# A change to a kernel

A Trainium2 kernel in raw Bass. Each change is traced through the code before it is run; then its result is given, and at the end why.

## The inputs

From the reference program:

~~~python
kernel_name = 'mk_gnn_ffn_d2_gnn_r16_5592f5'
~~~

The reference program's inputs, by name, type and shape:

~~~text
x: float32 [3125, 256]
src: int32 [103125]
dst: int32 [103125]
L0_gnn_W: float32 [4, 64, 256]
L0_gnn_att: float32 [4, 128]
L0_ffn_sW1: float32 [256, 256]
L0_ffn_sb1: float32 [256]
L0_ffn_sW2: float32 [256, 128]
L0_ffn_sb2: float32 [128]
L0_ffn_sW3: float32 [128, 256]
L0_ffn_sb3: float32 [256]
L0_ffn_eW1: float32 [4, 256, 128]
L0_ffn_eb1: float32 [4, 128]
L0_ffn_eW2: float32 [4, 128, 64]
L0_ffn_eb2: float32 [4, 64]
L0_ffn_eW3: float32 [4, 64, 256]
L0_ffn_eb3: float32 [4, 256]
L0_ffn_gW: float32 [256, 4]
L0_ffn_gb: float32 [4]
L1_gnn_W1: float32 [256, 256]
L1_gnn_b1: float32 [256]
L1_gnn_W2: float32 [256, 256]
L1_gnn_b2: float32 [256]
L1_gnn_a: float32 [1]
L1_ffn_attention_mask: float32 [8, 1, 1, 256]
L1_ffn_wr: float32 [256, 1]
L1_ffn_br: float32 [1]
L1_ffn_w1: float32 [256, 1024]
L1_ffn_b1: float32 [1024]
L1_ffn_w2: float32 [1024, 256]
L1_ffn_b2: float32 [256]
~~~

## The kernel

This version passes the check below. Parts that the changes do not touch are left out, as marked.

~~~python
import concourse.bass as bass
from concourse import mybir
from contextlib import ExitStack, contextmanager
import itertools
FP32 = mybir.dt.float32
BF16 = mybir.dt.bfloat16
FP32R = mybir.dt.float32r
I32 = mybir.dt.int32
ALU = mybir.AluOpType
ACT = mybir.ActivationFunctionType
AXX = mybir.AxisListType.X
N = 3125
# ... lines 13 to 15 left out
F = 256
KF = F // 128
HEADS = 4
# ... lines 19 to 24 left out
WIN = 256
# ... lines 26 to 35 left out
QB = U * P
# ... lines 37 to 110 left out
def normalize_batch(v, X, H, MV, rstd, i, hready, t_ready, dve, first):
    for u in range(U):
# ... lines 113 to 115 left out
        v.tensor_scalar(H[:, u, :], X[:, bass.ds(t, 1), :].rearrange("p a f -> p (a f)"),
                        MV[:, bass.ds(t, 1), 0:1].rearrange("p a b -> p (a b)"),
                        rstd[:, bass.ds(t, 1)], ALU.subtract, ALU.mult).then_inc(hready, 1)
# ... lines 119 to 146 left out
def edges_and_projection_phase(k):
# ... lines 148 to 152 left out
    with scope(nc, k) as (sb, pb, sem):
# ... lines 154 to 205 left out
        lo = sb("lo", [P, U, WIN], BF16)
# ... lines 207 to 227 left out
        with nc.Block() as block:
# ... lines 229 to 288 left out
            def _(dve):
# ... lines 290 to 297 left out
                def normalize(i):
# ... lines 299 to 301 left out
                    for t in range(i * U, (i + 1) * U):
                        v.tensor_scalar(X[:, t, :], X[:, t, :], mv[:, t, 0:1], rstd[:, t:t + 1], ALU.subtract, ALU.mult).then_inc(h_ready, 1)
# ... lines 304 to 345 left out
                cut_keys(nc, v, low, win, rel, rq_i, rq_f, rq, lo)
                v.nop().then_inc(cut_ready, 1)
                v.tensor_scalar(short[:, :], thr[:, 1, :], float(N), None, ALU.mult)
                v.tensor_tensor(out=more[:, :], in0=base2[:, 1, :], in1=base2[:, 0, :], op=ALU.subtract)
# ... lines 350 to 447 left out
            def _(pe):
# ... lines 449 to 495 left out
                transpose_cuts(t_, k, rq, lo, ps_q, ps_l).then_inc(cut_psum, 1)
# ... lines 497 to 506 left out
def cut_keys(nc, v, low, win, rel, rq_i, rq_f, rq, lo):
# ... lines 508 to 515 left out
    v.scalar_tensor_tensor(out=lo[:, :, :], in0=rq_f[:, :, :], scalar=-float(P), in1=rel[:, :, :], op0=ALU.mult, op1=ALU.add)
    v.tensor_scalar(rq[:, :, :], rq_f[:, :, :], -1.0, float(P), ALU.max, ALU.min)
    v.drain()
def transpose_cuts(t_, k, rq, lo, ps_q, ps_l):
    for j in range(U):
        for c in range(2):
            n = 2 * j + c
            for cut, ps in ((rq, ps_q), (lo, ps_l)):
# ... lines 524 to 573 left out
def count_phase(k):
    nc = k.nc
    v, a, t_ = nc.vector, nc.scalar, nc.tensor
    with scope(nc, k) as (sb, pb, sem):
# ... lines 578 to 580 left out
        blk = [k.blk, k.kinds_mem[:, 0:T * QB].rearrange("p (t d) -> p t d", t=T)]
# ... lines 582 to 601 left out
        with nc.Block() as block:
# ... lines 603 to 608 left out
            def _(dve):
                top_b = k.top[:, :].unsqueeze(1).to_broadcast([P, T, HEADS])
                v.tensor_tensor(out=src_exp[:, :, :, 0], in0=k.es[:, :, :], in1=top_b, op=ALU.subtract)
# ... lines 612 to 619 left out
                v.tensor_tensor(out=k.dst_exp[:, :, :, 0], in0=u_dst[:, :, :], in1=m_dst[:, :, :], op=ALU.subtract)
                v.tensor_tensor(out=k.dst_exp[:, :, :, 1], in0=k.dst_exp[:, :, :, 1], in1=m_dst[:, :, :], op=ALU.subtract)
# ... lines 622 to 648 left out
                for m in range(EARLY):
# ... lines 650 to 652 left out
                    lower_kinds(k, m).then_inc(k.kinds_done, GROUPS[m][1])
                v.drain()
            @block.scalar
            def _(act):
# ... lines 657 to 661 left out
                def hist_out(j, w, u):
                    act.wait_ge(hist_done, U * (U * j + w) + u + 1)
                    for b, groups in enumerate(HB):
                        n = len(groups) * G
                        last = a.activation(
                            blk[j % 2][:, :, bass.ds(w * P + u * G * U + groups[0] * G, n)],
# ... lines 668 to 738 left out
            def _(sp):
# ... lines 740 to 744 left out
                for j in range(U - 1):
                    sp.wait_ge(blk_done, U * U * (j + 1) + U)
                    sp.wait_ge(blk_stored, 32 * j + 64)
                    for lo_, hi_ in SPLIT:
                        sp.dma_start(k.counts[:, j * QB:(j + 1) * QB].rearrange("(t p) d -> p t d", p=P)[lo_:hi_],
                                     blk[j % 2][lo_:hi_, :, :]).then_inc(blk_stored, 16)
# ... lines 751 to 759 left out
def more_windows_phase(k, r):
    nc = k.nc
    v, t_, g = nc.vector, nc.tensor, nc.gpsimd
    with scope(nc) as (sb, pb, sem):
# ... lines 764 to 769 left out
        rq, lo = (k.kinds_mem[:, (8 + c) * keys:(9 + c) * keys].rearrange("p (u w) -> p u w", u=U) for c in range(2))
# ... lines 771 to 773 left out
        with nc.Block() as block:
# ... lines 775 to 785 left out
            def _(dve):
# ... lines 787 to 792 left out
                cut_keys(nc, v, low, win, rel, rq_i, rq_f, rq, lo)
# ... lines 794 to 799 left out
            def _(pe):
                pe.wait_ge(cut_ready, 1)
                transpose_cuts(t_, k, rq, lo, ps_q, ps_l).then_inc(cut_psum, 1)
def store_last_block(k, sp):
    for lo_, hi_ in SPLIT:
        sp.dma_start(k.counts[:, (U - 1) * QB:N].rearrange("(t p) d -> p t d", p=P)[lo_:hi_],
                     k.blk[lo_:hi_, :, :]).then_inc(k.blk_stored, 16)
# ... lines 807 to 831 left out
def more_counts_phase(k):
    nc = k.nc
    v, t_ = nc.vector, nc.tensor
    with scope(nc) as (sb, pb, sem):
# ... lines 836 to 843 left out
        with nc.Block() as block:
# ... lines 845 to 856 left out
            def _(dve):
                with dve.Fori(0, T) as i:
# ... lines 859 to 876 left out
                    v.tensor_tensor(out=low[:, :, :], in0=acc[:, :, :], in1=high[:, :, :], op=ALU.subtract)
# ... lines 878 to 948 left out
def gat_attend_phase(k, name, planes):
# ... lines 950 to 955 left out
    with scope(nc) as (sb, pb, sem):
# ... lines 957 to 977 left out
        with nc.Block() as block:
# ... lines 979 to 994 left out
            def _(dve):
# ... lines 996 to 1005 left out
                v.tensor_tensor(out=rows[:, 0, :, :].rearrange("p h t -> p t h"), in0=k.ed[:, :, :], in1=ec[:, :, :], op=ALU.subtract)
                v.scalar_tensor_tensor(out=rows[:, 1, :, :].rearrange("p h t -> p t h"), in0=k.ed[:, :, :], scalar=0.01,
                                       in1=ec[:, :, :], op0=ALU.mult, op1=ALU.subtract)
# ... lines 1009 to 1066 left out
                with act.Fori(1, HEADS) as h:
                    head(h, False)
                head_sums(HEADS - 1)
            @block.tensor
            def _(pe):
                pe.wait_ge(rows_ready, 1)
                for j in range(2):
                    t_.transpose(ps[0:HEADS * T, j, 0:P], rows[:, j, :, :].rearrange("p h t -> p (h t)"), k.ident[0:P, 0:P])
                t_.drain().then_inc(rows_psum, 1)
                def back(h, r):
                    pe.wait_ge(head_out, NC * (h + 1) + NC)
                    if r > 0:
                        pe.wait_ge(back_out, NR * h + r)
                    for s in range(min(7, T - 7 * r)):
                        t = 7 * r + s
                        last = t_.transpose(ps_t[0:P, s * D1:(s + 1) * D1], sums[:, t * P:(t + 1) * P], k.ident[0:D1, 0:D1])
                    last.then_inc(back_psum, 1)
                def head(h, first):
                    for t in range(TT):
                        pe.wait_ge(w_done, TT * h + t + 1)
                        if first and t == 0:
                            pe.wait_ge(rowsT_ready, 1)
                        for c in range(NC):
                            n = min(512, N - 512 * c)
                            if t == 0:
                                pe.wait_ge(head_out, NC * h + c + 1)
                            last = t_.matmul(ps[0:D1, c, 0:n], zt[:, t % RC, :], e1[:, t % R1, 512 * c:512 * c + n],
                                             start=(t == 0), stop=(t == TT - 1))
                        last.then_inc(pv_done, 1)
                        if not first and t >= 2 and t % 2 == 0 and (t - 2) // 2 < NR:
                            back(h - 1, (t - 2) // 2)
                head(0, True)
                with pe.Fori(1, HEADS) as h:
                    head(h, False)
                for r in range(NR):
                    back(HEADS - 1, r)
def gat_finish_phase(k):
    nc = k.nc
    v = nc.vector
    with scope(nc) as (sb, pb, sem):
        den = sb("den", [P, HEADS, T], FP32)
        st = sb("fin_bn_st", [P, U, 6], FP32)
        mv = sb("fin_bn_mv", [P, U, 2], FP32)
        x_in = sem("x_in_again")
        with nc.Block() as block:
            @block.sync
            def _(sp):
                sp.dma_start(k.X[:, :, :], k.x.rearrange("(t p) f -> p t f", p=P)).then_inc(x_in, 16)
            @block.vector
            def _(dve):
                v.tensor_scalar(den[:, :, :], k.acc[:, :, :, DH], 1e-16, None, ALU.max)
                v.drain()
                v.reciprocal(den[:, :, :], den[:, :, :])
                v.drain()
                for h in range(HEADS):
                    v.tensor_tensor(out=k.acc[:, h, :, 0:DH], in0=k.acc[:, h, :, 0:DH],
                                    in1=den[:, h, :].unsqueeze(2).to_broadcast([P, T, DH]), op=ALU.mult)
                v.drain()
                dve.wait_ge(x_in, 16)
                for h in range(HEADS):
                    v.tensor_tensor(out=k.X[:, :, h * DH:(h + 1) * DH], in0=k.X[:, :, h * DH:(h + 1) * DH],
                                    in1=k.acc[:, h, :, 0:DH], op=ALU.add)
                v.drain()
                layernorm_stats(nc, dve, v, k.X, st, mv, k.MV)
                v.memset(k.num[:, :, :, :], 0.0)
                v.drain()
GROUPS = ((0, 4), (4, 4), (8, 4), (12, 4), (16, 4), (20, 5))
RING = 3
SLOTS = 13
KINDS = SLOTS * 2 * QB + 4 * U * W3 + 10
EARLY = 2
def slots_of(m):
    first = 4 * (m % RING)
    return first, first + GROUPS[m][1]
def kinds_of(k):
    return k.kinds_mem[:, 0:SLOTS * 2 * QB].rearrange("p (s e d) -> p s e d", s=SLOTS, e=2)
def mask_tile(k, h, t, slot):
    return k.nc.scalar.activation(kinds_of(k)[:, slot, 0, :], k.ed_b[:, h, :], ACT.Relu, scale=MASK_SCALE, bias=k.es_mask[:, t, h:h + 1])
def upper_kinds(k, m):
    t0, n = GROUPS[m]
# ... lines 1147 to 1157 stand in the diff
    v.drain()
    v.reciprocal(k.den[:, :, :, :], k.den[:, :, :, :])
    v.drain()
    v.tensor_tensor(out=k.num[:, :, :, 0:DH], in0=k.num[:, :, :, 0:DH], in1=k.den[:, :, :, :].to_broadcast([P, HEADS, U, DH]), op=ALU.mult)
    v.drain()
def add_heads(v, k, block):
    x = k.X[:, bass.ds(U * block, U), :].rearrange("p u (h d) -> p h u d", h=HEADS)
    v.tensor_tensor(out=x, in0=x, in1=k.num[:, :, :, 0:DH], op=ALU.add)
    v.drain()
def gat_separable_phase(k):
    nc = k.nc
    v, a, t_ = nc.vector, nc.scalar, nc.tensor
    NM = len(GROUPS)
    BANK = ((0, 1, 2, 3, 4), (5, 6, 7, 3, 4))
# ... lines 1172 to 1178 stand in the diff
        cnt, ed_b = k.blk, k.ed_b
        kinds = kinds_of(k)
        sums_at = SLOTS * QB
        slope, both = (k.kinds_mem[:, :].bitcast(FP32)[:, sums_at + c * U * W3:sums_at + (c + 1) * U * W3].rearrange("p (u w) -> p u w", u=U)
                       for c in range(2))
        num, den = k.num, k.den
        st = sb("set_bn_st", [P, U, 6], FP32)
        mv = sb("set_bn_mv", [P, U, 2], FP32)
        minus = k.iota_mem[0:P, 0:WN * HEADS * WQ].rearrange("p (w h c) -> p w h c", w=WN, h=HEADS)
        ps = pb("ps_sets", [128, 8, 512], FP32)
        x_in = sem("x_in_again")
        cnt_in = [sem(f"cnt_in{m}") for m in range(NM)]
        ed_in = [sem(f"ed_in{h}") for h in range(HEADS)]
        mask_done, kinds_done, group_done = k.mask_done, k.kinds_done, sem("group_done")
        bank_done, slope_done, bank_free = sem("bank_done"), sem("slope_done"), sem("bank_free")
        act_passed, staged_out = sem("act_passed"), sem("staged_out")
        def data(b):
            return (b + U - 1) % U
        def free_slot(n):
            s = n % ST_SLOTS
            return k.cut_mem[:, s * ST_ROWS:(s + 1) * ST_ROWS]
        with nc.Block() as block:
            @block.gpsimd
            def _(pool):
                clear_past(k, pool)
            @block.sync
            def _(sp):
                sp.sem_inc(group_done, NM - 1)
                sp.sem_inc(bank_free, 2 * U)
                def load_ed(j, h):
                    for lo_, hi_ in SPLIT:
                        sp.dma_start(ed_b[lo_:hi_, h, :],
                                     k.ed_dram[h, bass.ds(j * U, U), :].rearrange("(a t) p -> a (t p)", a=1).to_broadcast([hi_ - lo_, QB]))\
                            .then_inc(ed_in[h], 16)
                def load_cnt(j, m):
                    t0, n = GROUPS[m]
                    for lo_, hi_ in SPLIT:
                        sp.dma_start(cnt[lo_:hi_, t0:t0 + n, :],
                                     k.counts.rearrange("(t p) d -> p t d", p=P)[lo_:hi_, t0:t0 + n, bass.ds(j * QB, QB)]).then_inc(cnt_in[m], 16)
                def stage(some):
                    for n in some:
                        if n < ST_ATT:
                            fetch_transposed(k, sp, n, free_slot(n))
                        if n >= ST_COUNT + ST_LAG:
                            store_transposed(k, sp, n - ST_LAG, free_slot(n - ST_LAG))
                wait_staged(k, sp, ST_COUNT)
                sp.sem_inc(staged_out, 1)
                sp.wait_ge(mask_done, T)
                sp.wait_ge(k.blk_stored, 32 * U + 32)
                store_last_block(k, sp)
                sp.wait_ge(mask_done, 2 * T)
                for lo_, hi_ in SPLIT:
                    sp.dma_start(k.X[lo_:hi_, :, :], k.x.rearrange("(t p) f -> p t f", p=P)[lo_:hi_]).then_inc(x_in, 16)
                sp.wait_ge(k.blk_stored, 32 * U + 64)
                for b in range(1, U):
                    for h in range(HEADS - 1):
                        sp.wait_ge(mask_done, T * (HEADS * (b - 1) + h + 1))
                        load_ed(b - 1, h)
                        if b > 1:
                            at = ST_COUNT + ST_HEAD * ((HEADS - 1) * (b - 2) + h)
                            stage(range(at, at + ST_HEAD))
                    for m in range(NM):
                        if m == NM - 2:
# ... lines 1242 to 1247 stand in the diff
            def _(act):
                def scaled(b, h, some):
                    q = HEADS * b + h
                    for u in some:
                        pos = ORDER.index(u)
                        act.wait_ge(bank_free, U * q + U + pos + 1)
                        act.sem_inc(act_passed, 1)
                        act.wait_ge(bank_done, U * q + pos + 1)
                        act.sem_inc(act_passed, 1)
                        a.activation(slope[:, u, :], ps[0:P, BANK[h % 2][u], WP:WP + W3], ACT.Copy,
                                     scale=k.dst_exp[:, bass.ds(U * data(b) + u, 1), h, 1:2].rearrange("p a e -> p (a e)")).then_inc(slope_done, 1)
                def masks(b, h, m, part, first):
                    t0, n = GROUPS[m]
                    if first and h == 0 and m < EARLY:
                        return
                    if first and h == 0 and m == NM - 1:
                        act.wait_ge(staged_out, 1)
                        act.sem_inc(act_passed, 1)
                    if m == 0 and part[0] == 0 and not first:
                        act.wait_ge(ed_in[h], 32 * b)
                        act.sem_inc(act_passed, 1)
                    if part[0] == 0 and m == RING - 1:
                        if not (first and h == 0):
                            act.wait_ge(bank_done, U * (HEADS * b + h))
                            act.sem_inc(act_passed, 1)
                    elif part[0] == 0:
                        act.wait_ge(group_done, (NM - 1) * (HEADS * b + h) + (m + RING + 1 if m < RING else m - RING + NM))
                        act.sem_inc(act_passed, 1)
                    for s in range(*part):
                        mask_tile(k, h, t0 + s, slots_of(m)[0] + s).then_inc(mask_done, 1)
                def block_masks(b, first):
                    for h in range(HEADS):
                        before = None if first and h == 0 else (b, h - 1) if h else (b - 1, HEADS - 1)
                        for m in range(NM):
                            n = GROUPS[m][1]
                            if m == 1 and before:
                                masks(b, h, m, (0, 2), first)
                                scaled(*before, SHARED)
                                masks(b, h, m, (2, n), first)
                                scaled(*before, OWN)
                            else:
                                masks(b, h, m, (0, n), first)
                block_masks(0, True)
                with act.Fori(1, U) as b:
                    block_masks(b, False)
                scaled(U - 1, HEADS - 1, ORDER)
            @block.vector
            def _(dve):
                def make_kinds(b, h, m):
                    q = HEADS * b + h
                    t0, n = GROUPS[m]
                    if h == 0 and not isinstance(b, int):
# ... lines 1300 to 1310 stand in the diff
                        dve.wait_ge(slope_done, U * q + ORDER.index(u) + 1)
                        if h == 0:
                            v.tensor_copy(k.dst_sums[:, bass.ds(U * data(b) + u, 1), :].rearrange("p a e -> p (a e)"),
                                          ps[0:P, BANK[0][u], 0:2 * WP].rearrange("p (e c) -> p e c", e=2)[:, :, W3:WP].rearrange("p e a -> p (e a)"))
                        v.scalar_tensor_tensor(out=both[:, u, :], in0=ps[0:P, BANK[h % 2][u], 0:W3],
                                               scalar=k.dst_exp[:, bass.ds(U * data(b) + u, 1), h, 0:1].rearrange("p a e -> p (a e)"),
                                               in1=slope[:, u, :], op0=ALU.mult, op1=ALU.add).then_inc(bank_free, 1)
                def add_parts(h):
                    v.tensor_tensor(out=num[:, h, :, :], in0=both[:, :, 0:D1], in1=both[:, :, D1:2 * D1], op=ALU.add)
                    v.drain()
                    v.tensor_tensor(out=num[:, h, :, :], in0=num[:, h, :, :], in1=both[:, :, 2 * D1:W3], op=ALU.add)
                    v.drain()
                def block_kinds(b, first):
                    for h in range(HEADS):
                        before = None if first and h == 0 else (b, h - 1) if h else (b - 1, HEADS - 1)
                        for m in range(NM):
                            if before:
                                if m == 1:
                                    add_full(*before, SHARED)
                                if m == 2:
                                    add_full(*before, OWN)
                                if m == 3:
                                    v.drain()
                                    add_parts((h - 1) % HEADS)
                            if not first:
                                if m == 4 and h == 0:
                                    head_shares(v, k)
                                if m == 5 and h == 0:
                                    add_heads(v, k, data(b - 1))
                                if m == 4 and h == 1:
                                    batch_stats(v, k.X, st, mv, k.MV, data(b - 1))
                            if not (first and h == 0 and m < EARLY):
                                make_kinds(b, h, m)
                v.tensor_scalar(minus[:, :, :, 0:W3], zrows(k)[:, W0:W0 + WN, :, 1, 0:W3], -1.0, None, ALU.mult)
                v.memset(minus[:, :, 0, W3:WP], -1.0)
                v.drain()
                block_kinds(0, True)
                dve.wait_ge(x_in, 32)
                with dve.Fori(1, U) as b:
                    block_kinds(b, False)
                add_full(U - 1, HEADS - 1, ORDER)
                v.drain()
                add_parts(HEADS - 1)
            @block.tensor
            def _(pe):
                parts = zrows(k)
                for j in range(U):
                    for h in range(HEADS):
                        q = HEADS * j + h
                        for m, (t0, n) in enumerate(GROUPS):
                            pe.wait_ge(kinds_done, T * q + t0 + n)
                            turns = [OWN, SHARED] if m == 0 else [SHARED, OWN] if m == NM - 1 else [range(U)]
                            for some in turns:
                                for s in range(n):
                                    t = t0 + s
                                    for u in some:
                                        if t == 0:
                                            pe.wait_ge(bank_free, U * q + ORDER.index(u) + 1 + (U if u in SHARED else 0))
                                        width = WP if h == 0 else W3
                                        z = [parts[:, t, h, e, 0:width] for e in range(2)]
# ... lines 1371 to 1377 stand in the diff
                                            last = t_.matmul(out[1], kind[1], z[1], start=False, stop=(t == T - 1))
                                        if t == T - 1:
                                            last.then_inc(bank_done, 1)
                            if m < NM - 1:
                                last.then_inc(group_done, 1)
HALF = (QB + 1) // 2
HALVES = [(0, HALF), (HALF, QB - HALF)]
def column(ap):
    return ap.rearrange("(p a) -> p a", a=1)
def moe_phase(k):
    nc = k.nc
    v, a, t_ = nc.vector, nc.scalar, nc.tensor
    X, wr = k.X, k.args
    EX, H2 = 4, 64
    NB1 = 6
    PAIRS = EX // 2
    KNOWN = (slice(0, LAST_DATA * U), slice((LAST_DATA + 1) * U, T))
    FO = 2 * (1 + NB1 + PAIRS + 1)
    E1 = EX + 1
    GR = 4 * E1
    with scope(nc, k) as (sb, pb, sem):
        H = sb("h_moe", [P, U, F], FP32)
        HT = sb("hT_moe", [128, KF, QB], FP32)
        st = sb("bn_st_m", [P, U, 6], FP32)
        mv = sb("bn_mv_m", [P, U, 2], FP32)
        MV = k.MV
        std = sb("std_m", [P, T], FP32)
        rstd = sb("rstd_m", [P, T], FP32)
        eps = sb("eps_m", [P, 1], FP32)
        warm = sb("warm_m", [P, 1], FP32)
        w1 = sb("moe_w1", [128, KF, NB1, 128], FP32)
        w2p = sb("moe_w2p", [128, EX, 128], FP32)
        w2s = sb("moe_w2s", [128, KF, 128], FP32)
        w3p = sb("moe_w3p", [128, PAIRS, F], FP32)
        w3s = sb("moe_w3s", [128, F], FP32)
        b3 = sb("moe_b3", [GR, F], FP32)
        b3_hi = sb("moe_b3_hi", [GR, F], FP32)
        b3_lo = sb("moe_b3_lo", [GR, F], FP32)
        b3_parts = sb("moe_b3_parts", [GR, F], FP32R)
        is_hi = sb("moe_is_hi", [GR, 1], FP32)
        is_lo = sb("moe_is_lo", [GR, 1], FP32)
        b1 = sb("moe_b1", [128, NB1], FP32)
        b2p = sb("moe_b2p", [128, PAIRS], FP32)
        b2s = sb("moe_b2s", [128, 1], FP32)
        gw = sb("gate_w", [128, KF, EX], FP32)
        gb = sb("gate_b", [EX, 1], FP32)
        pick_hi = sb("moe_pick_hi", [GR, PAIRS, 128], FP32)
        pick_lo = sb("moe_pick_lo", [GR, PAIRS, 128], FP32)
        pick = sb("moe_pick", [GR, PAIRS, 128], FP32R)
        A1 = sb("moe_a1", [128, NB1, QB], FP32)
        A2p = sb("moe_a2p", [128, PAIRS, QB], FP32)
        A2s = sb("moe_a2s", [128, QB], FP32)
        lgT = sb("gate_logitsT", [EX, QB], FP32)
        lg = sb("gate_logits", [P, U, EX], FP32)
        ge = sb("gate_exp", [P, U, EX], FP32)
        m1 = sb("gate_m1", [P, U, EX], FP32)
        m2 = sb("gate_m2", [P, U, EX], FP32)
        prio = sb("gate_prio", [P, U, EX], FP32)
        g1 = sb("gate_s1", [P, U], FP32)
        g2 = sb("gate_s2", [P, U], FP32)
        g3 = sb("gate_s3", [P, U], FP32)
        g5 = sb("gate_weights", [P, U, GR], FP32)
        g5_parts = g5[:, :, :].rearrange("p u (a b e) -> p u a b e", a=2, b=2)
        gT = sb("gate_weightsT", [GR, QB], FP32R)
        ps_t = pb("ps_tm", [128, 3, 512], FP32)
        ps_f = pb("ps_fm", [128, 2, 512], FP32)
        ps_o = pb("ps_om", [128, 3, 512], FP32)
        line = sb("m_line", [P, U, F], FP32)
        top = sb("m_top_bits", [P, U, F], FP32)
        half = sb("m_half", [P, U], FP32)
        root_i = sb("m_root_i", [P, U], I32)
        root = sb("m_root", [P, U], FP32)
        square = sb("m_square", [P, U], FP32)
        top_split, hi_out = sem("m_top_split"), sem("m_hi_out")
        bias2_in, shared_in = sem("m_bias2_in"), sem("m_shared_in")
        cleared, first_in, bias_in, w_in = sem("m_cleared"), sem("m_first_in"), sem("m_bias_in"), sem("m_w_in")
        b3_in, b3_top, b3_split = sem("m_b3_in"), sem("m_b3_top"), sem("m_b3_split")
        picks_done, stats_done, std_done = sem("m_picks"), sem("m_stats"), sem("m_std")
        h_ready, t_ready, ht_ready = sem("m_h_ready"), sem("m_t_ready"), sem("m_ht_ready")
        f_done, f_out, share_psum, share_out = sem("m_f_done"), sem("m_f_out"), sem("m_share_psum"), sem("m_share_out")
# ... lines 1458 to 1463 left out
        with nc.Block() as block:
# ... lines 1465 to 1498 left out
            def _(pool):
# ... lines 1500 to 1522 left out
                g.tensor_tensor(out=b3_lo[:, :], in0=b3[:, :], in1=b3_hi[:, :], op=ALU.subtract)
# ... lines 1524 to 1531 left out
            def _(dve):
# ... lines 1533 to 1557 left out
                def gates(i):
# ... lines 1559 to 1562 left out
                    v.tensor_tensor(out=lg[:, :, :], in0=logits, in1=bc(g1), op=ALU.subtract)
# ... lines 1564 to 1576 left out
                    v.tensor_tensor(out=g3[:, :], in0=g1[:, :], in1=g3[:, :], op=ALU.subtract)
# ... lines 1578 to 1593 left out
                    for r in range(2):
                        v.tensor_tensor(out=g5_parts[:, :, r, 1, 0:EX], in0=lg[:, :, :], in1=g5_parts[:, :, r, 0, 0:EX], op=ALU.subtract)
                    v.drain().then_inc(g_ready, 1)
                def gated(i):
                    for c in range(PAIRS):
                        for j, (lo, n) in enumerate(HALVES):
                            dve.wait_ge(f_out, FO * i + 2 + 2 * (1 + NB1 + c) + j + 1)
                            dve.wait_ge(share_psum, 2 * PAIRS * i + 2 * c + j + 1)
                            v.tensor_tensor(out=A2p[:, c, lo:lo + n], in0=ps_t[:, j, 0:n], in1=A2p[:, c, lo:lo + n], op=ALU.mult)
# ... lines 1603 to 1628 left out
                def lines(i):
                    for u in range(U):
                        t = i * U + u
                        v.tensor_scalar(line[:, u, :], row_of(X, t), MV[:, bass.ds(t, 1), 0:1].rearrange("p a b -> p (a b)"),
                                        k.rstd[:, bass.ds(t, 1)], ALU.subtract, ALU.mult)
# ... lines 1634 to 1637 left out
                    v.tensor_tensor(out=k.pa[:, bass.ds(i * U, U), 0:F], in0=line[:, :, :], in1=top[:, :, :], op=ALU.subtract)
# ... lines 1639 to 1666 left out
            def _(act):
# ... lines 1668 to 1678 left out
                def layers(i, lines):
                    m = 0
                    for lo, n in HALVES:
                        act.wait_ge(f_done, FO * i + m + 1)
                        a.activation(lgT[:, lo:lo + n], ps_f[0:EX, m % 2, 0:n], ACT.Identity, bias=gb[:, 0:1]).then_inc(f_out, 1)
                        m += 1
                    for o in range(NB1):
                        for lo, n in HALVES:
                            act.wait_ge(f_done, FO * i + m + 1)
                            a.activation(A1[:, o, lo:lo + n], ps_f[:, m % 2, 0:n], ACT.Relu, bias=b1[:, o:o + 1]).then_inc(f_out, 1)
# ... lines 1689 to 1703 left out
                    for c in range(PAIRS):
                        for lo, n in HALVES:
                            act.wait_ge(f_done, FO * i + m + 1)
                            a.activation(A2p[:, c, lo:lo + n], ps_f[:, m % 2, 0:n], ACT.Relu, bias=b2p[:, c:c + 1]).then_inc(f_out, 1)
                            m += 1
                    for lo, n in HALVES:
                        act.wait_ge(f_done, FO * i + m + 1)
                        a.activation(A2s[:, lo:lo + n], ps_f[:, m % 2, 0:n], ACT.Relu, bias=b2s[:, 0:1]).then_inc(f_out, 1)
# ... lines 1712 to 1733 left out
            def _(pe):
# ... lines 1735 to 1744 left out
                def layers(i, first=False):
# ... lines 1746 to 1749 left out
                    for lo, n in HALVES:
                        free(m)
                        for q in range(KF):
                            last = t_.matmul(ps_f[0:EX, m % 2, 0:n], gw[:, q, :], HT[:, q, lo:lo + n], start=(q == 0), stop=(q == KF - 1))
                        last.then_inc(f_done, 1)
                        m += 1
                    for o in range(NB1):
                        if first and o == EX:
                            pe.wait_ge(shared_in, 16 * KF)
                        for lo, n in HALVES:
                            free(m)
                            for q in range(KF):
                                last = t_.matmul(ps_f[:, m % 2, 0:n], w1[:, q, o, :], HT[:, q, lo:lo + n], start=(q == 0), stop=(q == KF - 1))
# ... lines 1763 to 1774 left out
                    for c in range(PAIRS):
                        for j, (lo, n) in enumerate(HALVES):
                            free(m)
                            for e in (2 * c, 2 * c + 1):
                                last = t_.matmul(ps_f[:, j, 0:n], w2p[:, e, :], A1[:, e, lo:lo + n], start=(e % 2 == 0), stop=(e % 2 == 1))
# ... lines 1780 to 1785 left out
                        for j, (lo, n) in enumerate(HALVES):
# ... lines 1787 to 1789 left out
                            t_.matmul(ps_t[:, j, 0:even], pick[:, c, :], gT[:, lo:lo + even], start=True, stop=True).then_inc(share_psum, 1)
                    for j, (lo, n) in enumerate(HALVES):
                        free(m)
                        for q in range(KF):
                            last = t_.matmul(ps_f[:, j, 0:n], w2s[:, q, :], A1[:, EX + q, lo:lo + n], start=(q == 0), stop=(q == KF - 1))
# ... lines 1795 to 1825 left out
def row_dots(v, k, i, junk, some=range(U)):
# ... lines 1827 to 1829 left out
    for u in some:
        t = i * U + u
        v.scalar_tensor_tensor(out=junk[:, u, :], in0=k.X[:, t, :], scalar=k.stat[:, t, 0:1], in1=k.wr_b[:, :],
                               op0=ALU.subtract, op1=ALU.mult, accum_out=k.dot[:, t:t + 1])
# ... lines 1834 to 1843 left out
def rest_rows(v, k, i, rest):
    for u in range(U):
        t = i * U + u
        v.tensor_scalar(rest[:, u, :], k.X[:, t, :], k.stat[:, t, 0:1], k.stat[:, t, 1:2], ALU.subtract, ALU.mult)
# ... lines 1848 to 1869 left out
class Choice:
    def __init__(self, sb, sem, name, tiles, take, groups, memory=None):
# ... lines 1872 to 1896 left out
        self.hi = sb(name + "hi", [P, tiles], FP32)
        self.lo = sb(name + "lo", [P, 2 * self.pairs], BF16)
# ... lines 1899 to 1905 left out
def choice_start(v, s):
    v.memset(s.run[:, 0:1], 0.0)
    if s.T % 2:
        v.memset(s.lo[:, s.T:2 * s.pairs], -1.0)
# ... lines 1910 to 1939 left out
def choice_places(dve, v, k, s, pos, ids, memory_free=lambda: None):
# ... lines 1941 to 1957 left out
    v.tensor_copy(s.hi[:, :], s.hi_i[:, :])
    v.drain()
    v.scalar_tensor_tensor(out=s.lo[:, 0:s.T], in0=s.hi[:, :], scalar=-float(P), in1=pos[:, :], op0=ALU.mult, op1=ALU.add)
    memory_free()
    v.tensor_tensor(out=s.hot_hi[:, :, :], in0=k.tile_no[:, 0:s.NT].unsqueeze(1).to_broadcast([P, s.T, s.NT]),
                    in1=s.hi[:, :].unsqueeze(2).to_broadcast([P, s.T, s.NT]), op=ALU.is_equal)
# ... lines 1964 to 1966 left out
    lo_pairs = s.lo[:, :].rearrange("p (a c) -> p a c", c=2)
# ... lines 1968 to 1992 left out
def convolutions_phase(k, name, counts, countsT, later):
# ... lines 1994 to 2011 left out
    with scope(nc, later) as (sb, pb, sem):
# ... lines 2013 to 2052 left out
        with nc.Block() as block:
# ... lines 2054 to 2219 left out
            def _(dve):
# ... lines 2221 to 2228 left out
                def split(n, i):
                    v.tensor_scalar(tmp[:, :, :].bitcast(I32), full[:, :, :].bitcast(I32), HI_MASK, None, ALU.bitwise_and)
                    v.drain().then_inc(top_done, 1)
                    v.tensor_tensor(out=ROWS[(n + 1) % 2][:, bass.ds(i * U, U), 0:F], in0=full[:, :, :], in1=tmp[:, :, :],
                                    op=ALU.subtract).then_inc(lo_done, 1)
# ... lines 2234 to 2270 left out
                def means_out(n, i, some=range(U)):
                    q = U * n + i
                    for kk in some:
# ... lines 2274 to 2283 left out
                        hi, lo = ps[0:P, kk, F:2 * F], ps[0:P, kk, 0:F]
# ... lines 2285 to 2288 left out
                        v.scalar_tensor_tensor(out=first[:, kk, :], in0=lo, scalar=share, in1=rows, op0=ALU.mult, op1=ALU.add)
                        v.drain()
                        v.scalar_tensor_tensor(out=(k.last_rows if end else full)[:, kk, :], in0=hi, scalar=share, in1=first[:, kk, :],
# ... lines 2292 to 2300 left out
                def layernorm(out, i):
                    for u in range(U):
                        t = i * U + u
                        v.tensor_scalar(out[:, u, :], row_of(X, t), k.MV[:, bass.ds(t, 1), 0:1].rearrange("p a b -> p (a b)"),
                                        rstd[:, bass.ds(t, 1)], ALU.subtract, ALU.mult)
# ... lines 2306 to 2393 left out
            def _(act):
# ... lines 2395 to 2400 left out
                def hi(n, i):
# ... lines 2402 to 2423 left out
                for n in range(3):
                    if n == 0:
                        widen(0, 0, {U - 1: last_root, 2 * U + 2: lambda: hi(-1, U - 1)})
                    else:
                        widen(n, 0, {3 * U + 2: lambda: hi(n - 1, U - 1)})
                    with act.Fori(1, U) as i:
                        widen(n, i, {3 * U + 2: lambda: hi(n, i - 1)})
                widen(3, 0, {3 * U + 2: lambda: hi(2, U - 1)})
# ... lines 2432 to 2445 left out
def ffn_phase(k):
# ... lines 2447 to 2451 left out
    GROUP = ((0, 3), (3, NTS - 3), (NTS, 3), (NTS + 3, NT - NTS - 3))
# ... lines 2453 to 2457 left out
    def cols(g):
        t0, n = GROUP[g]
        return sum(ROWS[t0:t0 + n])
    def banks(g):
        t0, n = GROUP[g]
        return [list(range(s, min(s + 2, n))) for s in range(0, n, 2)]
    BANKN = [len(banks(g)) for g in range(NGR)]
    with scope(nc) as (sb, pb, sem):
# ... lines 2466 to 2502 left out
        with nc.Block() as block:
# ... lines 2504 to 2519 left out
            def _(pool):
# ... lines 2521 to 2527 left out
                for g in range(EARLY_GROUPS, NGR):
                    t0, n = GROUP[g]
                    for c in range(t0, t0 + n):
# ... lines 2531 to 2538 left out
            def _(dve):
                def normalize(g):
                    t0, n = GROUP[g]
                    dve.wait_ge(rows_in[g], 16 * n)
                    for c in range(t0, t0 + n):
                        x = rows(c)
                        v.tensor_scalar(H[0:ROWS[c], c, :], x[:, 0:F], x[:, F:F + 1], x[:, F + 1:F + 2], ALU.subtract, ALU.mult).then_inc(h_ready, 1)
                    v.drain()
                def add_rows(g):
                    t0, n = GROUP[g]
                    for c in range(t0, t0 + n):
# ... lines 2550 to 2552 left out
                def last_weights():
# ... lines 2554 to 2558 left out
                    for u in range(U):
                        t = L * U + u
                        v.scalar_tensor_tensor(out=junk[:, u, :], in0=X[:, t, :], scalar=k.stat[:, t, 0:1], in1=k.wr_b[:, :],
                                               op0=ALU.subtract, op1=ALU.mult, accum_out=k.dot[:, t:t + 1])
# ... lines 2563 to 2579 left out
                def results(g):
                    t0, n = GROUP[g]
                    for b, tiles in enumerate(banks(g)):
                        dve.wait_ge(o_done, sum(BANKN[0:g]) + b + 1)
                        for i, u in enumerate(tiles):
                            c = t0 + u
# ... lines 2586 to 2588 left out
                        for u in tiles:
                            c = t0 + u
# ... lines 2591 to 2632 left out
            def _(act):
                a.activation(warm[:, :], k.eps[:, :], ACT.Gelu_apprx_tanh)
                def copies(g):
                    t0, n = GROUP[g]
                    for b, tiles in enumerate(banks(g)):
                        act.wait_ge(t_ready, sum(BANKN[0:g]) + b + 1)
                        for i, u in enumerate(tiles):
                            m = ROWS[t0 + u]
# ... lines 2641 to 2656 left out
            def _(pe):
                def transposes(g):
                    t0, n = GROUP[g]
                    for b, tiles in enumerate(banks(g)):
                        if g:
                            pe.wait_ge(ht_ready, sum(BANKN[0:g]))
                        for i, u in enumerate(tiles):
                            c = t0 + u
# ... lines 2665 to 2683 left out
                def results(g, after={}):
                    t0, n = GROUP[g]
                    pe.wait_ge(f_out, HB8 * (g + 1))
                    for b, tiles in enumerate(banks(g)):
                        if g > 1:
                            pe.wait_ge(o_free, sum(BANKN[0:g - 2]) + min(b + 1, BANKN[g - 2]))
                        for i, u in enumerate(tiles):
                            m = ROWS[t0 + u]
# ... lines 2692 to 2717 left out
    for engine in (nc.sync, nc.gpsimd, nc.vector, nc.scalar, nc.tensor):
        engine.nop()
def program(nc, **args):
# ... lines 2721 to 2738 left out
    with scope(nc) as (sb, pb, sem):
        k.win_in, k.more_in = sem("win_in"), sem("more_in")
        k.blk_stored, k.ed_first = sem("blk_stored"), sem("ed_first")
        k.mask_done, k.kinds_done = sem("mask_done"), sem("kinds_done")
# ... lines 2743 to 2765 left out
        with nc.sbuf_tensor("iota_mem", [128, GROUPS[2][1] * HEADS * WQ], BF16) as k.iota_mem, nc.sbuf_tensor("arena", [P, ARENA], BF16) as k.arena:
# ... lines 2767 to 2770 left out
            with nc.sbuf_tensor("ed_rows", [P, HEADS, QB], FP32) as k.ed_b, nc.sbuf_tensor("blk", [P, T * QB + 1], BF16) as blk_mem, \
                    nc.sbuf_tensor("kinds_mem", [128, KINDS], BF16) as k.kinds_all:
                k.kinds_mem = k.kinds_all[0:P]
                k.blk = blk_mem[:, 0:T * QB].rearrange("p (t d) -> p t d", t=T)
# ... lines 2775 to 2848 left out
~~~

## The check

Each version is built for the chip and then run in the instruction-level simulator with its race detector on. The run must end, and the outputs must be finite and agree with the reference within bounds. A version can fail by a data race, a semaphore race, a deadlock, NaN or inf, wrong values, a read of memory that it has not written, or a refusal by the build. The simulator fills memory that was never written with NaN and refuses most reads of bytes that still belong to an earlier tile. The race detector takes semaphore waits and drains, with what follows from them, as order. Queue order serves between TensorE's matmuls and transposes, except in the row-tile case below; on another engine it does not order a compute instruction's write after an earlier compute instruction's read, whatever the distance. It also counts as data races, when nothing orders them, two engines on one PSUM bank and 32-partition quadrant, reads included; two matmuls from different row tiles of one tiling mode into one bank and quadrant; and two Pool instructions in which different Q7 cores both read or both write the same 16 partitions, the cores being counted from each operand's start partition. A wait on an engine's compute instruction covers its earlier compute instructions. Most reads of SBUF or PSUM bytes last written under another tensor's name are refused, padding included.

## Change 1, to the kernel above

~~~diff
--- before.py
+++ after.py
@@ -1147,11 +1147,12 @@
     lo, hi = slots_of(m)
     kinds = kinds_of(k)
     return k.nc.vector.tensor_tensor(out=kinds[:, lo:hi, 0, :], in0=kinds[:, lo:hi, 0, :], in1=k.blk[:, t0:t0 + n, :], op=ALU.min)
-def lower_kinds(k, m):
+def lower_kinds(k, m, skip=0):
     t0, n = GROUPS[m]
     lo, hi = slots_of(m)
     kinds = kinds_of(k)
-    return k.nc.vector.tensor_tensor(out=kinds[:, lo:hi, 1, :], in0=k.blk[:, t0:t0 + n, :], in1=kinds[:, lo:hi, 0, :], op=ALU.subtract)
+    return k.nc.vector.tensor_tensor(out=kinds[:, lo + skip:hi, 1, :], in0=k.blk[:, t0 + skip:t0 + n, :], in1=kinds[:, lo + skip:hi, 0, :],
+                                     op=ALU.subtract)
 LAST_DATA = U - 2
 def head_shares(v, k):
     v.tensor_scalar(k.den[:, :, :, :], k.num[:, :, :, DH:D1], 1e-16, None, ALU.max)
@@ -1172,7 +1173,7 @@
     ORDER = (3, 4, 0, 1, 2)
     SHARED, OWN = (3, 4), (0, 1, 2)
     WHOLE = 2
-    WHOLE_HEADS = (0, 1)
+    WHOLE_TILES = (4, 4, 2, 2)
     W0, WN = GROUPS[WHOLE]
     SETS = U * HEADS
     with scope(nc, k) as (sb, pb, sem):
@@ -1242,6 +1243,8 @@
                             sp.wait_ge(mask_done, T * HEADS * b)
                             load_ed(b - 1, HEADS - 1)
                         sp.wait_ge(kinds_done, T * (HEADS * b - 1) + sum(GROUPS[m]))
+                        if m == WHOLE:
+                            sp.wait_ge(group_done, (NM - 1) * HEADS * b + m + 1)
                         load_cnt(b - 1, m)
                 stage(range(ST_ATT, ST_ATT + ST_LAG))
             @block.scalar
@@ -1300,11 +1303,12 @@
                         dve.wait_ge(cnt_in[m], 32 * b)
                     dve.wait_ge(mask_done, T * q + t0 + n)
                     above = upper_kinds(k, m)
-                    if m == WHOLE and h in WHOLE_HEADS:
+                    skip = WHOLE_TILES[h] if m == WHOLE else 0
+                    if skip == n:
                         above.then_inc(kinds_done, n)
                         return
                     v.drain()
-                    lower_kinds(k, m).then_inc(kinds_done, n)
+                    lower_kinds(k, m, skip).then_inc(kinds_done, n)
                 def add_full(b, h, some):
                     q = HEADS * b + h
                     for u in some:
@@ -1371,7 +1375,7 @@
                                         out = [ps[0:P, BANK[h % 2][u], e * WP:e * WP + width] for e in range(2)]
                                         kind = [kinds[:, slots_of(m)[0] + s, e, u * P:(u + 1) * P] for e in range(2)]
                                         t_.matmul(out[0], kind[0], z[0], start=(t == 0), stop=False)
-                                        if m == WHOLE and h in WHOLE_HEADS:
+                                        if m == WHOLE and s < WHOLE_TILES[h]:
                                             t_.matmul(out[1], kind[0], minus[:, s, h, 0:width], start=False, stop=False)
                                             last = t_.matmul(out[1], cnt[:, t, u * P:(u + 1) * P], z[1], start=False, stop=False)
                                         else:
~~~

### Trace

1. Hunks in order.
   - `lower_kinds` gains `skip=0`, which trims the first `skip` tiles from output, `k.blk` input and `kinds` input alike.
   - `WHOLE_HEADS = (0, 1)` becomes `WHOLE_TILES = (4, 4, 2, 2)`.
   - SP gains a wait on `group_done` before `load_cnt(b - 1, m)` for m == 2.
   - `make_kinds` takes `skip` from the tuple and returns early when `skip == n`.
   - TensorE picks the `minus`/`cnt` form by `s < WHOLE_TILES[h]`.

2. Names and shapes. Every line of `gat_separable_phase` is printed or stands in the diff, and no use of `WHOLE_HEADS` survives. `h` is a Python integer from `range(HEADS)` in both DVE and TensorE code, even inside `Fori`, so `WHOLE_TILES[h]` indexes normally. For m = 2, `GROUPS[2]` is (8, 4) and `slots_of(2)` is first = 4*2 = 8, so slots 8 to 11. With skip 2 the output is `kinds[:, 10:12, 1, :]`, in0 is `k.blk[:, 10:12, :]`, in1 is `kinds[:, 10:12, 0, :]`: three shapes [P, 2, QB] that agree. The call in `count_phase` passes no skip and keeps the whole group.

3. Does `skip == n` fire in the wrong place? For m other than 2, skip is 0 while n is 4 or 5, so never. For m = 2, heads 0 and 1 give 4 == 4, so the early return is as before; heads 2 and 3 give 2, so drain and a trimmed subtract follow. `kinds_done` rises by n = 4 on either path, so T per head is unchanged.

4. Do TensorE and DVE agree on which tiles lack a lower part? Head 2: s = 0, 1 take `kind[0]` with `minus` and `cnt`; s = 2, 3 take `kind[1]`, slots 10 and 11, which DVE wrote. Head 0: all four use `cnt`. No tile reads an `e = 1` slot left from an earlier group.

5. Is `minus` filled for heads 2 and 3? The writer is `v.tensor_scalar(minus[:, :, :, 0:W3], zrows(k)[:, W0:W0 + WN, :, 1, 0:W3], -1.0, ...)`, with a full slice over heads. Only head 0 reads to WP, and `v.memset(minus[:, :, 0, W3:WP], -1.0)` covers that. For h = 2, `width` is W3, entirely within the written columns. The view takes WN*HEADS*WQ = 4*HEADS*WQ elements, exactly the `iota_mem` size `GROUPS[2][1] * HEADS * WQ`. The writes are drained before `block_kinds(0, True)`, and the `kinds_done` wait for group 2 of the first head needs a DVE increment after that drain. The body of `clear_past` is left out; nothing printed puts it on `iota_mem`.

6. Arithmetic. The lower part is cnt − kind0. The new form adds kind0·(−z1) and cnt·z1 into `out[1]`, the same sum. Operands are the bf16 counts and minima and the negated z rows, and accumulation is fp32, so only rounding order differs. `z[1]` for tile t = 8 + s pairs with `minus[:, s, h]`, from zrows tile W0 + s = 8 + s: the indices match.

7. PSUM flags. At m = 2, t is 8 to 11, so neither t == 0 nor t == T − 1 holds; `start=False, stop=False` on the two extra products neither clears nor ends the group. `out[0]` at t == 0 cleared the bits of the bank, and `out[1]` accumulates in its own columns. Bank and column choice are unaltered.

8. The riskier matter is cnt's lifetime. TensorE now reads `cnt[:, 8:10, ...]` at head 3, the final head before SP reloads the group. Does `kinds_done` at T*(4b − 1) + 12 cover that read? No: it is DVE's signal that precedes TensorE's work. The new wait must cover it. SP starts `group_done` at NM − 1 = 5, and TensorE adds 5 per head, one per m < 5. After head q = 4b − 1, group 2, the value is 5 + 5(4b − 1) + 3 = 20b + 3. The code waits for `(NM - 1) * HEADS * b + m + 1` = 20b + 3.
   - b = 1: 23 = 5 + 15 + 3, i.e. q = 3, group 2.
   - b = 2: 43 = 5 + 35 + 3, i.e. q = 7.
   - b = 4 (U is 5, from the length of `ORDER`): 83 = 5 + 75 + 3, i.e. q = 15.
   The increment sits on `last`, the final matmul of group 2. The Trainium skill's TensorE page says matmuls start and complete in program order, so the earlier `cnt` reads are covered too.

9. Head 2's reads of `cnt` come earlier in the same stream, hence are also covered. DVE's upper read of all four tiles at head 3 is covered by the retained `kinds_done` wait, since the lower instruction follows the upper and a drain. The final block has no reload after it.

10. Reads after the reload: DVE waits `cnt_in[m]` at h == 0 of the new block, then increments `kinds_done`, which TensorE awaits before any group-2 matmul. Heads 2 and 3 inherit that order. For block 0, `cnt` is left by the earlier phase, and `store_last_block` only reads it; SP then waits on `blk_stored` before the first reload.

11. Can SP's added wait close a cycle? SP holds back `load_cnt(b-1, 2)`, later cnt groups, and `load_ed(b-1, 3)`. TensorE at q = 4b − 1, group 2 needs `kinds_done` up to T*q + 12, already met by SP's previous wait, and `bank_free` at t == 0. For SHARED that is 5q + pos + 6; with the initial 10 it needs the previous head's `add_full`, issued on DVE at m == 1, before `make_kinds` for m == 2. OWN banks need only two heads back. `add_full` needs `slope_done` from ACT, which issues `scaled` at m == 1 of that head. None of these awaits a load behind SP's new wait: head 3's ed row was loaded a block earlier, and the next block's cnt is wanted only by q = 4b. The chain ends.

12. Semaphore race on `group_done`? SP's own 5 precede its wait in program order, and the other increments come from TensorE alone, in order. The value 20b + 3 can be met by only one set of increments. ACT's waits are untouched.

13. Slot reuse: slots 8 to 12 of `kinds` are rewritten by ACT for m = 5 after `group_done` for group 2 of the same head, (5q) + 5 − 3 + 6 = 5q + 8 = 5 + 5q + 3. That covers the `kind[0]` reads of the new form as well as DVE's writes, since the increment is still on the group's final matmul.

14. Weighing: the riskiest new access is TensorE's head-3 read of `cnt` tiles 8 and 9 against the reload DMA. It is closed by `sp.wait_ge(group_done, (NM - 1) * HEADS * b + m + 1)`, whose count is exact. No fault was found in shapes, unwritten bytes, PSUM or waits. The forecast is that the version passes.

Verdict before the run: it passes the check (chance of passing: 92 in 100).

### Result

The version passed the check. It also gave the right result on a Trainium2 chip.

## Why change 1 passed

A near version failed with a data race:

~~~text
RaceCondition: Single-core race (core 0)
READ(blk) without proper synchronization with prior op WRITE(blk) that updates cnt_in2 to 16, but this READ only waited on cnt_in2 >= 0. The prior op is SDMA packets on HWDGE queue of SP (qSPDynamicHW) engines 0,1,2,3,4,5,6,7,8,9,10,11,12,13,14,15 (#106 on engine 0).
Prior Instruction I-6330 :  SP DMACopy wait:S[kinds_done]>=87 out=[dt.bfloat16@blk_set+5000:[[15626, 112], [625, 4], [1, 625]]] in=[dt.bfloat16@counts_set+3125000:[[3125, 112], [390625, 4], [1, 625]]] queue=qSPDynamicHW mode=Copy oob_is_err=True cce_op=AluOpType.bypass single_packet=False ant_dge_precooked=True  update:S[cnt_in2]+=16
[cut]
~~~

From that version to this one:

~~~diff
--- before.py
+++ after.py
@@ -1244,4 +1244,6 @@
                             load_ed(b - 1, HEADS - 1)
                         sp.wait_ge(kinds_done, T * (HEADS * b - 1) + sum(GROUPS[m]))
+                        if m == WHOLE:
+                            sp.wait_ge(group_done, (NM - 1) * HEADS * b + m + 1)
                         load_cnt(b - 1, m)
                 stage(range(ST_ATT, ST_ATT + ST_LAG))
~~~

With `WHOLE_TILES = (4, 4, 2, 2)`, TensorE also reads `cnt` in heads 2 and 3. `load_cnt(b - 1, 2)` then overwrites tiles 8 to 11. The old wait, `kinds_done` at T*(4b − 1) + 12, is DVE's signal that TensorE may start head 3's group 2, so it cannot cover that read.

The added `group_done` wait asks for 20b + 3: SP's 5, 5 for each of 4b − 1 earlier heads, and 3 in this head. The third increment sits on group 2's final matmul. The Trainium skill's TensorE page says matmuls complete in program order, so the `cnt` reads before it are covered.

The near version lacks only this wait. Its write carries `wait:S[kinds_done]>=87`, which is 25*3 + 12 for b = 1, at `blk_set+5000`, tile 8 of 625 columns. The racing reader is not named; likely it is the head-3 matmul on `cnt[:, t, ...]`, which needs no `cnt_in2` from this reload. The deciding rule, that DVE's signal to a consumer does not show the consumer finished, comes from the code.

Before the change only heads 0 and 1 read `cnt` on TensorE. Head 3's group-2 masks wait for `bank_done` of U*(4b − 1), so those reads, and now head 2's, had ended before `kinds_done` could reach the value.

The trace in hindsight. The forecast was right. Step 8 decided it: it asked whether `kinds_done` covers the head-3 read, answered no, and recounted `group_done` as 23, 43 and 83 for b = 1, 2 and 4, all of which agree with the code. The near run confirms that the old wait alone is too weak, and the pass settles the doubt about a cycle in step 11 for the simulator. Step 5 noted that the body of `clear_past` is left out and relied on nothing printed placing it on `iota_mem`; the pass shows no clash there.

To carry over. When a change makes a consumer read the source buffer in a later iteration than before, check that the wait before that buffer's reload counts the consumer's own completion, not the signal that lets the consumer start.
